# A change to a kernel

A Trainium2 kernel in raw Bass. Each change is traced through the code before it is run; then its result is given, and at the end why.

## The inputs

From the reference program:

~~~python
kernel_name = 'mk_macaron_d1_jaxref_r4_3ccc56'
~~~

The reference program's inputs, by name, type and shape:

~~~text
L0_attn_x: float32 [8, 512, 256]
L0_attn_wq_w: float32 [256, 256]
L0_attn_wk_w: float32 [256, 256]
L0_attn_wv_w: float32 [256, 256]
L0_attn_q_norm_w: float32 [256]
L0_attn_k_norm_w: float32 [256]
L0_attn_alpha_w: float32 [1, 16384]
L0_attn_theta_w: float32 [1, 16384]
L0_attn_eta_w: float32 [1, 16384]
L0_attn_mem_w0: float32 [512, 256]
L0_attn_mem_w1: float32 [256, 512]
L0_attn_mem_ln_w: float32 [256]
L0_ffn_router_w: float32 [256, 8]
L0_ffn_router_b: float32 [8]
L0_ffn_sw1: float32 [256, 512]
L0_ffn_sb1: float32 [512]
L0_ffn_sw2: float32 [512, 256]
L0_ffn_sb2: float32 [256]
L0_ffn_rw1: float32 [8, 256, 512]
L0_ffn_rb1: float32 [8, 512]
L0_ffn_rw2: float32 [8, 512, 256]
L0_ffn_rb2: float32 [8, 256]
~~~

## The kernel

This version passes the check below. Parts that the changes do not touch are left out, as marked.

~~~python
import concourse.bass as bass
from concourse import mybir
from collections import namedtuple
from contextlib import ExitStack
B, S, D = 8, 512, 256
CH = 64
NM = S // CH
NT = B * CH // 128
TOK = NT * 128
I = 512
E = 8
NU = E + 1
DC, IC = D // 128, I // 128
B_LOW = 32
B_K = B_LOW + NU
WE = DC * I + IC * D
MEMW = IC * D + DC * I + D
SX = 64.0
SW = 64.0
SH = 16.0
SK = 16.0
LN_EPS, RMS_EPS = 1e-5, 1e-6
H_SCALE = 0.5 * SH / (SK * SW)
# ... lines 24 to 26 left out
C_RB = C_B1 + NU * IC
# ... lines 28 to 32 left out
C_KN = C_AW + 3 * D
C_QN = C_KN + D
# ... lines 35 to 38 left out
        self.sem, self.per = sem, per
    def at(self, occurrence, k=None):
        return occurrence * self.per + (self.per if k is None else k)
def macaron_kernel(nc, x_in, w_experts, w_attn, mem_in, consts_in, out):
# ... lines 43 to 46 left out
    with ctx:
        def sb(name, shape, dt=F):
            return ctx.enter_context(nc.sbuf_tensor(name, shape, dt))
        def ev(name, per=1):
            return Event(ctx.enter_context(nc.semaphore(name)), per)
# ... lines 52 to 58 left out
        xt = sb("xt", [128, 2, NT, D])
        fx_hi = sb("fx_hi", [128, 2, DC, TOK], H)
        fx_lo = sb("fx_lo", [128, 2, DC, TOK], H)
        gel = sb("gel", [128, IC, TOK])
        hh = sb("hh", [128, 2, IC, TOK], H)
        hl = sb("hl", [128, 2, IC, TOK], H)
        mem = sb("mem", [128, MEMW])
        sur = sb("sur", [128, MEMW])
        w1n = sb("w1n", [128, DC, I])
        reg_a = sb("reg_a", [128, MEMW])
# ... lines 69 to 73 left out
        kn = sb("kn", [128, NT, D])
        kv = sb("kv", [128, NT, D])
        hp = sb("hp", [128, NT, I])
# ... lines 77 to 90 left out
        knb, qnb = cst[:, C_KN:C_KN + D], cst[:, C_QN:C_QN + D]
        rb = cst[:, C_RB:C_RB + E]
        rev = cst[:, C_REV:C_REV + E]
        b2 = sur[:, 0:D]
# ... lines 95 to 99 left out
        tnh = reg_a[:, 0:NT * I].rearrange("p (j i) -> p j i", j=NT)
        ht_hi, ht_lo = parts(reg_a[:, 0:IC * TOK], IC, TOK)
        grad = reg_a
        sp = reg_b[:, :].rearrange("p (j i) -> p j i", j=NT)
        dz = sp
        xna, yn = reg_c, reg_c
        gy = reg_d
        reg_b4 = reg_b[:, 0:NT * D].rearrange("p (j d) -> p j d", j=NT)
        def xnf(M):
            return reg_d if isinstance(M, int) and M < 2 else reg_b4
        ax_hi, ax_lo = parts(reg_e[:, :], DC, TOK)
        pr = reg_e[:, :].rearrange("p (j d) -> p j d", j=NT)
# ... lines 112 to 114 left out
        w1_hi, w1_lo = parts(reg_d[:, :, :].rearrange("p j d -> p (j d)"), IC, D)
        tnh_q = hp
        junk = reg_f[:, 0, 0:D]
        mem_w1t = mem[:, 0:IC * D].rearrange("p (c d) -> p c d", c=IC)
        mem_w0t = mem[:, IC * D:IC * D + DC * I].rearrange("p (c i) -> p c i", c=DC)
        mem_ln = mem[:, IC * D + DC * I:MEMW]
# ... lines 121 to 127 left out
        gate_in, gate_tanh, gate = col(NT + 2), col(NT + 2), col(NT + 2)
        k_ms, k_ms_eps, k_r = col(NT), col(NT), col(NT)
        y_ms, y_ms_eps, y_r, y_rs, theta_r = (col(NT) for _ in range(5))
# ... lines 131 to 138 left out
        ps_s = [bank(f"ps_s{i}") for i in range(4)]
        Place = namedtuple("Place", "hi lo t_banks q_banks tanh silu q qt_banks")
        usual_place = Place(ax_hi, ax_lo, ps_s[0:2], ps_s[0:2], tnh_q[:, :, 0:D], sp[:, :, 0:D], kn[:, :, :],
                            ps_s[2:4])
        first_place = Place(hh[:, 0, 0:DC, :], hl[:, 0, 0:DC, :], ps_y, ps_y, gel[:, :, D:2 * D], gel[:, :, 0:D],
                            kv[:, :, :], ps_h)
        def place(a):
            return first_place if isinstance(a, int) and a == NM else usual_place
        def tanh_z(a):
            return gel[:, :, :] if isinstance(a, int) and a == NM - 1 else tnh
        c_in, c_rest = ev("constants_loaded", 16), ev("more_constants_loaded", 16)
        mem_ld = ev("memory_loaded", 16)
        stage_ld = [ev(f"stage{i}_loaded", 16) for i in range(2)]
        x_ld = ev("x_loaded", 16)
        x_st = ev("x_stored", 16)
# ... lines 154 to 161 left out
        mm1_ps = ev("hidden_in_psum", IC)
        gelu_ok, hid_hi, hid_lo = ev("gelu_done", IC), ev("hidden_hi", IC), ev("hidden_lo", IC)
# ... lines 164 to 181 left out
        k_ok, kv_ok = ev("k_done", NT), ev("k_minus_v")
        kt_ps, kt_h, kt_ok = ev("kT_in_psum", DC), ev("kT_hi", DC), ev("kT_lo", DC)
        z_ps, z_th, h_ok = ev("z_in_psum", NT), ev("z_tanh", NT), ev("hidden_mem", NT)
        d2_ok = ev("silu_derivative", 2)
# ... lines 186 to 192 stand in the diff
        dln_ps, dln_ok = ev("dln_in_psum"), ev("dln_copied")
        dyt_ps, dyt_ok = ev("dyT_in_psum", DC), ev("dyT_copied", DC)
        dh_ps, dz_ok = ev("dh_in_psum", NT), ev("dz_done", NT)
        dw_ps, dw_ok, dw_sq = ev("dW_in_psum", 4), ev("dW_copied", 4), ev("grad_squares", 5)
# ... lines 197 to 202 stand in the diff
        block = ctx.enter_context(nc.Block())
        @block.sync
        def _(sp_eng):
            eng = sp_eng
            def load_x(M, src):
                eng.dma_start(xt[:, M % 2, :, :].rearrange("p j d -> p (j d)"), src)\
                   .then_inc(x_ld.sem, 16)
            eng.dma_start(xt[:, 0, :, :].rearrange("p j d -> p (j d)"), x_in[:, 0, :]).then_inc(x_ld.sem, 16)
# ... lines 211 to 214 left out
            eng.dma_start(mem[:, :], mem_in).then_inc(mem_ld.sem, 16)
# ... lines 216 to 223 left out
            def store(M, dst):
                eng.wait_ge(acc_ok.sem, acc_ok.at(NU * M + E))
                eng.wait_ge(b_ok.sem, b_ok.at(M))
                eng.dma_start(dst, xt[:, M % 2, :, :].rearrange("p j d -> p (j d)"))\
# ... lines 228 to 244 left out
        def _(pool):
# ... lines 246 to 249 left out
            pool.memset(unscale, 1.0 / (SH * SW)).then_inc(pool_c.sem, 1)
            pool.wait_ge(pool_c.sem, pool_c.at(0))
            def ln_rstd(n, occ):
                pool.wait_ge(ln_mv[n].sem, ln_mv[n].at(occ))
                pool.tensor_tensor(var_eps[n], mv[:, n, :, 1], ln_eps, ALU.add)\
                    .then_inc(ln_ve[n].sem, 1)
                pool.wait_ge(ln_ve[n].sem, ln_ve[n].at(occ))
                pool.tensor_tensor(rstd[n], var_eps[n], neg_half, ALU.pow).then_inc(ln_rs[n].sem, 1)
            def rms_inv(ms, ms_eps, r, have, mid, done, occ):
                pool.wait_ge(have.sem, have.at(occ))
                pool.tensor_tensor(ms_eps, ms, rms_eps, ALU.add).then_inc(mid.sem, 1)
                pool.wait_ge(mid.sem, mid.at(occ))
# ... lines 262 to 264 left out
            def y_rms(a):
                rms_inv(y_ms, y_ms_eps, y_r, y_sq, y_ve, y_ri, a)
                pool.wait_ge(y_ri.sem, y_ri.at(a, 1))
                pool.tensor_tensor(y_rs, y_r, unscale, ALU.mult).then_inc(y_ri.sem, 1)
            def ln_grad(a):
                pool.wait_ge(bw.sem, bw.at(a, 2))
                theta = gate[:, 0:NT].unsqueeze(2).to_broadcast([128, NT, D])
                for n, (dst, x, y, op) in enumerate(((gy[:, :, :], kv[:, :, :], theta, ALU.mult),
                                                     (gy[:, :, :], gy[:, :, :], yn[:, :, :], ALU.mult),
                                                     (gy[:, 0:2, :], gy[:, 0:2, :], gy[:, 2:4, :], ALU.add),
                                                     (gy[:, 0, :], gy[:, 0, :], gy[:, 1, :], ALU.add))):
# ... lines 276 to 278 left out
            def scan(a, next_tile=None, after_y=None):
# ... lines 280 to 285 left out
                pool.tensor_tensor(theta_r, y_r, gate[:, 0:NT], ALU.mult).then_inc(tr_ok.sem, 1)
# ... lines 287 to 290 left out
                pool.tensor_tensor(waited[4], rms_eps[:, 0:1], rms_eps[:, 0:1], ALU.add)
                pool.partition_all_reduce(nrm_all, nrm_sum, 128, bass.bass_isa.ReduceOp.add).then_inc(n_sum.sem, 1)
# ... lines 293 to 311 left out
        def _(pe):
# ... lines 313 to 319 left out
            def mm1(M, e):
                u = NU * M + e
                for c in range(IC):
                    if not (isinstance(M, int) and M == 0 and e == 0 and c < 2):
                        pe.wait_ge(gelu_ok.sem, gelu_ok.at(u, c - 1))
                    pairs = []
                    for dc in range(DC):
                        w = slice(dc * I + c * 128, dc * I + (c + 1) * 128)
# ... lines 328 to 330 left out
            def mm2(M, e):
                u = NU * M + e
                pe.wait_ge(hid_lo.sem, hid_lo.at(u))
                for b in range(2):
                    if not (isinstance(M, int) and M == 0 and e == 0):
                        pe.wait_ge(acc_ok.sem, acc_ok.at(u - 1, b + 1))
                    for j in (2 * b, 2 * b + 1):
                        pairs = []
                        for c in range(IC):
                            w = slice(DC * I + c * D, DC * I + (c + 1) * D)
                            t = slice(j * 128, (j + 1) * 128)
# ... lines 342 to 351 left out
            def ln_t(n, occ, *guards):
                src, banks = (xnf(occ), ps_s[2:4]) if n == 0 else (xna, place(occ).t_banks)
                transposes(src, banks, ln_tp[n], (ln_xn[n], ln_xn[n].at(occ)), *guards)
            def router(M, *guards):
                guard((ln_lo[0], ln_lo[0].at(M)), *guards)
                for j in range(NT):
                    t = slice(j * 128, (j + 1) * 128)
                    pairs = []
                    for c in range(DC):
                        w = slice(c * E, (c + 1) * E)
# ... lines 362 to 383 left out
            def project(a, first, width, where, ax_hi, ax_lo, *guards):
                guard((ln_lo[1], ln_lo[1].at(a)), *guards)
                for j in range(NT):
                    t = slice(j * 128, (j + 1) * 128)
                    pairs = []
                    for c in range(DC):
                        w = slice(first + c * width, first + (c + 1) * width)
                        pairs += [(ax_hi[:, c, t], wa_hi[:, w]), (ax_hi[:, c, t], wa_lo[:, w]),
                                  (ax_lo[:, c, t], wa_hi[:, w])]
                    products(where(j), pairs).then_inc(p_ps.sem, 1)
# ... lines 394 to 401 left out
            def z(a, *guards):
                guard((kt_ok, kt_ok.at(a)), *guards)
                for j in range(NT):
                    t = slice(j * 128, (j + 1) * 128)
                    pairs = []
                    for c in range(DC):
                        pairs += [(kt_hi[:, c, t], w0_hi[:, c, :]), (kt_hi[:, c, t], w0_lo[:, c, :]),
                                  (kt_lo[:, c, t], w0_hi[:, c, :])]
                    products(ps_s[j][:, :], pairs).then_inc(z_ps.sem, 1)
# ... lines 411 to 421 left out
            def y(a):
                guard((ht_ok, ht_ok.at(a)))
                for b in range(2):
                    for j in (2 * b, 2 * b + 1):
                        t = slice(j * 128, (j + 1) * 128)
                        pairs = []
                        for c in range(IC):
                            pairs += [(ht_hi[:, c, t], w1_hi[:, c, :]), (ht_hi[:, c, t], w1_lo[:, c, :]),
                                      (ht_lo[:, c, t], w1_hi[:, c, :])]
                        last = products(ps_s[b][:, (j % 2) * D:(j % 2 + 1) * D], pairs)
                    last.then_inc(y_ps.sem, 1)
            def dln_dyt(a):
                transposes(pr, ps_s[2:4], dyt_ps, (dy_ok, dy_ok.at(a)))
                guard((gy_ok, gy_ok.at(a)), (w1_ok, w1_ok.at(a)))
                products(ps_s[0][:, 0:D], [(ones, gy[:, 0, :])]).then_inc(dln_ps.sem, 1)
            def dh(a):
                guard((dyt_ok, dyt_ok.at(a)), (dln_ok, dln_ok.at(a)))
                for j in range(NT):
                    t = slice(j * 128, (j + 1) * 128)
                    products(ps_s[j][:, :], [(dyt[:, c, t], w1n[:, c, :]) for c in range(DC)])\
                        .then_inc(dh_ps.sem, 1)
            def dw1(a):
                guard((dz_ok, dz_ok.at(a)))
                for b in range(2):
                    for c in (2 * b, 2 * b + 1):
                        last = products(ps_s[b][:, (c % 2) * D:(c % 2 + 1) * D],
                                        [(hp[:, j, c * 128:(c + 1) * 128], pr[:, j, :]) for j in range(NT)])
                    last.then_inc(dw_ps.sem, 1)
            def dw0(a):
                for c in range(DC):
                    products(ps_s[2 + c][:, :],
                             [(kn[:, j, c * 128:(c + 1) * 128], dz[:, j, :]) for j in range(NT)])\
                        .then_inc(dw_ps.sem, 1)
            def w1_natural(a, *guards):
                guard((mem_ok, mem_ok.at(a)), *guards)
                for dc in range(DC):
                    for c in range(IC):
# ... lines 459 to 461 left out
            def experts(M, fill, first=False):
# ... lines 463 to 466 left out
                for e in range(NU):
# ... lines 468 to 471 left out
                    for step in fill.get(2 * e, ()):
                        step()
                    mm2(M, e)
                    for step in fill.get(2 * e + 1, ()):
                        step()
            def scan_fill(a, M, more=True):
                fill = {
# ... lines 479 to 485 left out
                    12: [lambda: w1_natural(a, (y_n, y_n.at(a)))],
# ... lines 487 to 490 left out
                if not more:
                    fill[13] = [lambda: dln_dyt(a), lambda: dh(a)]
                    fill[14], fill[15] = fill[15], []
                if more:
                    fill[8] = [lambda: ln_t(0, M + 1, (h_ok, h_ok.at(a)))]
                    fill[9] = [lambda: h_t(a, (ln_lo[0], ln_lo[0].at(M + 1)))]
                    fill[11] = [lambda: router(M + 1, (g_th, g_th.at(a)))]
                    fill[13] = [lambda: guard((lg_v, lg_v.at(M + 1, 1))), lambda: dln_dyt(a)]
                return fill
# ... lines 500 to 521 left out
            w1_natural(a, (y_n, y_n.at(a)))
# ... lines 523 to 533 left out
            def apply_fill(M):
                steps = apply_steps(M + 1)
                return {2: [steps[0], lambda: weights_t(M)], 4: steps[1:2],
                        5: [lambda: biases(M, (p_s, p_s.at(M + 1)))], 6: steps[2:3],
                        8: [lambda: guard((b_ok, b_ok.at(M))), steps[3]], 10: steps[4:5],
# ... lines 539 to 544 left out
        def _(act):
            act.dma_start(cst[:, 0:C_BLK], consts_in[:, 0:C_BLK]).then_inc(c_in.sem, 16)
            def copy(dst, src, scale=1.0):
                return act.activation(dst, src, ACT.Copy, scale=scale)
            def split_weights(k):
                act.wait_ge(stage_ld[k % 2].sem, stage_ld[k % 2].at(k // 2))
                if k < NU:
                    copy(we_hi[:, k, :], stage[k % 2], SW).then_inc(w_hi.sem, 1)
                else:
                    copy(wa_hi[:, :], stage[k % 2][:, 0:3 * DC * D], SW).then_inc(w_hi.sem, 1)
            def hidden(M, e):
                u = NU * M + e
                first = isinstance(M, int) and M == 0 and e == 0
                def high(c):
                    if c == 0 and not (isinstance(M, int) and M == 0 and e < 2):
                        act.wait_ge(mm2_ps.sem, mm2_ps.at(u - (1 if e == 0 else 2)))
                    act.wait_ge(gelu_ok.sem, gelu_ok.at(u, c + 1))
                    copy(hh[:, e % 2, c, :], gel[:, c, :], SH).then_inc(hid_hi.sem, 1)
                for c in range(IC):
# ... lines 564 to 566 left out
                    act.activation(gel[:, c, :], ps_h[c % 2][:, :], ACT.Gelu, scale=1.0 / (SX * SW),
                                   bias=cst[:, C_B1 + e * IC + c:C_B1 + e * IC + c + 1])\
# ... lines 569 to 571 left out
                high(IC - 1)
            def ln_high(n, occ):
                dst, banks = (fx_hi[:, occ % 2, :, :], ps_s[2:4]) if n == 0 else (place(occ).hi, place(occ).t_banks)
                for c in range(DC):
                    act.wait_ge(ln_tp[n].sem, ln_tp[n].at(occ, c + 1))
                    copy(dst[:, c, :], banks[c][:, :], SX).then_inc(ln_hi[n].sem, 1)
# ... lines 578 to 580 left out
            def weights_t(M):
                act.wait_ge(wt_ps.sem, wt_ps.at(M))
                copy(wgt_t.rearrange("u j t -> u (j t)"), ps_s[3][0:B_K, :]).then_inc(wt_ok.sem, 1)
            def gates(a):
                act.wait_ge(g_ps.sem, g_ps.at(a))
                act.activation(gate_tanh[:, 0:NT], ps_s[2][:, 0:NT], ACT.Tanh, scale=0.5).then_inc(g_th.sem, 1)
                act.activation(gate_tanh[:, NT:NT + 2], ps_s[2][:, NT:NT + 2], ACT.Tanh, scale=0.5 / B)\
                   .then_inc(g_th.sem, 1)
            def project(a, width, where, ready, dst, silu):
                for j in range(NT):
                    act.wait_ge(p_ps.sem, p_ps.at(a, ready(j)))
                    act.activation(dst[:, j, 0:width], where(j), ACT.Tanh, scale=0.5 / (SX * SW))\
                       .then_inc(p_th.sem, 1)
                for j in range(NT):
                    act.wait_ge(p_s.sem, p_s.at(a, j + 1))
                    act.wait_ge(p_sq.sem, p_sq.at(a, j))
                    act.activation(junk, silu[:, j, 0:D], ACT.Square, scale=1.0 / (2 * SX * SW * D ** 0.5),
                                   accum_out=k_ms[:, j:j + 1]).then_inc(p_sq.sem, 1)
            def project_kv(a):
                project(a, 2 * D, lambda j: ps_s[j][:, :], lambda j: j + 1, tnh, sp)
            def project_q(a):
                at = place(a)
                project(a, D, lambda j: at.q_banks[j // 2][:, (j % 2) * D:(j % 2 + 1) * D],
                        lambda j: 2 * (j // 2) + 2, at.tanh, at.silu)
            def k_t(a):
                act.wait_ge(p_sq.sem, p_sq.at(a))
                for c in range(DC):
                    act.wait_ge(kt_ps.sem, kt_ps.at(a, c + 1))
                    copy(kt_hi[:, c, :], place(a).qt_banks[c][:, :], SK).then_inc(kt_h.sem, 1)
            def z(a):
                for j in range(NT):
                    act.wait_ge(z_ps.sem, z_ps.at(a, j + 1))
                    act.activation(tanh_z(a)[:, j, :], ps_s[j][:, :], ACT.Tanh, scale=0.5 / (SK * SW))\
                       .then_inc(z_th.sem, 1)
            def h_t(a):
                if not (isinstance(a, int) and a == NM - 1):
                    act.wait_ge(d2_ok.sem, d2_ok.at(a))
                for c in range(IC):
                    act.wait_ge(ht_ps.sem, ht_ps.at(a, c + 1))
                    copy(ht_hi[:, c, :], ps_s[c][:, :], H_SCALE).then_inc(ht_h.sem, 1)
            def h_high(a):
                for c in range(IC):
                    act.wait_ge(h_ok.sem, h_ok.at(a, c + 1))
                    copy(ht_hi[:, c, :], hp[:, c, :], H_SCALE).then_inc(ht_h.sem, 1)
            def y(a):
                for j in range(NT):
                    act.wait_ge(y_ps.sem, y_ps.at(a, j // 2 + 1))
                    act.wait_ge(y_sq.sem, y_sq.at(a, j))
                    act.activation(junk, ps_s[j // 2][:, (j % 2) * D:(j % 2 + 1) * D], ACT.Square,
                                   scale=1.0 / (SH * SW * D ** 0.5), accum_out=y_ms[:, j:j + 1]).then_inc(y_sq.sem, 1)
            def y_norm(a):
                act.wait_ge(y_ri.sem, y_ri.at(a))
                for j in range(NT):
                    copy(yn[:, j, :], ps_s[j // 2][:, (j % 2) * D:(j % 2 + 1) * D], y_rs[:, j:j + 1])\
                        .then_inc(y_n.sem, 1)
            def dyt_copy(a):
                for c in range(DC):
                    act.wait_ge(dyt_ps.sem, dyt_ps.at(a, c + 1))
                    copy(dyt[:, c, :], ps_s[2 + c][:, :]).then_inc(dyt_ok.sem, 1)
                act.wait_ge(dln_ps.sem, dln_ps.at(a))
                copy(grad[:, IC * D + DC * I:MEMW], ps_s[0][:, 0:D]).then_inc(dln_ok.sem, 1)
            def dw(a, banks=range(4)):
# ... lines 643 to 651 stand in the diff
                                       accum_out=nrm[:, 4:5]).then_inc(dw_sq.sem, 1)
            def w1_natural(a):
                for c in range(DC):
# ... lines 655 to 662 stand in the diff
                for e in range(NU):
                    if e < NU - 1:
                        hidden(M, e + 1)
                    if e in prep:
                        split_weights(e + 2)
                    for step in fill.get(2 * e, ()):
                        step()
                    for step in fill.get(2 * e + 1, ()):
                        step()
            def scan_fill(a, M, more=True, after_update=True):
                fill = {
# ... lines 674 to 678 left out
                    10: [lambda: y(a), lambda: gates(a), lambda: y_norm(a)],
# ... lines 680 to 683 left out
                if not more:
                    fill[14], fill[15] = fill[15], []
                if after_update:
                    fill[4].insert(0, lambda: memory_high(a))
                if more:
                    fill[8] = [lambda: ln_high(0, M + 1)]
                    fill[13] = [lambda: router_exp(M + 1), lambda: dyt_copy(a)]
# ... lines 691 to 697 stand in the diff
            ln_high(0, 0)
            split_weights(0)
            router_exp(0)
            split_weights(1)
            def biases_high():
                act.wait_ge(b2_ld.sem, b2_ld.at(0))
                copy(b2p[0:B_K, :], b2[0:B_K, :], SW).then_inc(b2_h.sem, 1)
            experts(0, {2: [lambda: weights_t(0), biases_high], 8: [lambda: ln_high(0, 1)],
                        10: [lambda: router_exp(1)]}, prep=range(NU - 1))
            memory_high(0)
            experts(1, scan_fill(0, 1, after_update=False))
            with act.Fori(2, NM - 1) as M:
                experts(M, scan_fill(M - 1, M))
            experts(NM - 1, scan_fill(NM - 2, NM - 1, more=False))
            a = NM - 1
            memory_high(a)
            ln_high(1, a)
            project_kv(a)
            k_t(a)
            z(a)
            h_t(a)
            y(a)
            gates(a)
            y_norm(a)
# ... lines 722 to 728 left out
            memory_high(NM)
            for step in apply_steps(NM)[3:]:
                step()
            ln_high(0, NM)
            router_exp(NM)
# ... lines 734 to 740 stand in the diff
        @block.vector
        def _(dve):
            def low(dst, src, hi, scale):
                return dve.scalar_tensor_tensor(dst, src, scale, hi, ALU.mult, ALU.subtract)
            def over_d(c):
                return c.unsqueeze(2).to_broadcast([128, NT, D])
            def over_tiles(row, n=D):
                return row.unsqueeze(1).to_broadcast([128, NT, n])
            def split_weights(k):
                dve.wait_ge(w_hi.sem, w_hi.at(k))
                if k < NU:
                    low(we_lo[:, k, :], stage[k % 2], we_hi[:, k, :], SW).then_inc(w_lo.sem, 1)
                else:
                    low(wa_lo[:, :], stage[k % 2][:, 0:3 * DC * D], wa_hi[:, :], SW).then_inc(w_lo.sem, 1)
            def hidden(M, e):
                u = NU * M + e
                for c in range(IC):
                    dve.wait_ge(hid_hi.sem, hid_hi.at(u, c + 1))
                    low(hl[:, e % 2, c, :], gel[:, c, :], hh[:, e % 2, c, :], SH).then_inc(hid_lo.sem, 1)
            def accumulate(M, e):
# ... lines 761 to 767 left out
                for b in range(2):
                    dve.wait_ge(mm2_ps.sem, mm2_ps.at(u, b + 1))
                    for j in (2 * b, 2 * b + 1):
                        w = wacc[:, M % 2, j, e:e + 1] if e < E else 0.5 / (SH * SW)
                        x = xt[:, M % 2, j, :]
                        last = dve.scalar_tensor_tensor(x, ps_y[b][:, (j % 2) * D:(j % 2 + 1) * D], w, x,
                                                        ALU.mult, ALU.add)
                    last.then_inc(acc_ok.sem, 1)
            def layer_norm(n, occ, *waits):
                dst = xnf(occ) if n == 0 else xna
                for event, value in waits:
                    dve.wait_ge(event.sem, value)
                dve.memset(waited[2 * n], 0.0)
                for j in range(NT):
                    dve.bn_stats(stats[:, n, j, :], xt[:, occ % 2, j, :]).then_inc(ln_st[n].sem, 1)
                dve.wait_ge(ln_st[n].sem, ln_st[n].at(occ))
                dve.memset(waited[2 * n + 1], 0.0)
                for j in range(NT):
                    dve.bn_aggr(mv[:, n, j, :], stats[:, n, j, :]).then_inc(ln_mv[n].sem, 1)
                dve.wait_ge(ln_rs[n].sem, ln_rs[n].at(occ))
                for j in range(NT):
                    dve.tensor_scalar(dst[:, j, :], xt[:, occ % 2, j, :], mv[:, n, j, 0:1],
                                      rstd[n][:, j:j + 1], ALU.subtract, ALU.mult).then_inc(ln_xn[n].sem, 1)
            def ln_low(n, occ):
                f_lo, f_hi = fx_lo[:, occ % 2, :, :], fx_hi[:, occ % 2, :, :]
                at = place(occ)
                dst, hi, banks = (f_lo, f_hi, ps_s[2:4]) if n == 0 else (at.lo, at.hi, at.t_banks)
                for c in range(DC):
                    dve.wait_ge(ln_hi[n].sem, ln_hi[n].at(occ, c + 1))
                    low(dst[:, c, :], banks[c][:, :], hi[:, c, :], SX).then_inc(ln_lo[n].sem, 1)
            def logits(M):
                dve.wait_ge(lg_ps.sem, lg_ps.at(M))
                dve.scalar_tensor_tensor(lg[:, 0, :, :], ps_s[2][:, 0:NT * E].rearrange("p (j e) -> p j e", j=NT),
                                         1.0 / (SX * SW), over_tiles(rb, E), ALU.mult, ALU.add)\
                   .then_inc(lg_v.sem, 1)
            def router(M):
# ... lines 804 to 816 left out
                step(dve.tensor_reduce(tot, lg[:, 2, :, :], AX.X, ALU.add))
                step(dve.reciprocal(inv, tot))
                step(dve.tensor_tensor(prob, lg[:, 2, :, :], over_e(inv), ALU.mult))
                def first_of_largest(values, chosen):
                    step(dve.tensor_reduce(top, values, AX.X, ALU.max))
                    step(dve.tensor_tensor(eq, values, over_e(top), ALU.is_equal))
                    step(dve.tensor_tensor(order, eq, over_tiles(rev, E), ALU.mult))
# ... lines 824 to 826 left out
                step(dve.scalar_tensor_tensor(rest, s1, -4.0, prob, ALU.mult, ALU.add))
                first_of_largest(rest, s2)
                step(dve.tensor_tensor(s1, s1, s2, ALU.add))
                step(dve.scalar_tensor_tensor(rest, prob, SX, s1, ALU.mult, ALU.mult))
                step(dve.tensor_scalar(wgt[:, :, 0:E], rest, 1.0, None, ALU.mult))
                dve.tensor_scalar(wgt[:, :, B_LOW:B_LOW + E], rest, 1.0, None, ALU.mult)
                dve.tensor_tensor(wgt[:, :, NU:NU + E], rest, wgt[:, :, 0:E], ALU.subtract)
                dve.scalar_tensor_tensor(wacc[:, M % 2, :, :], prob, 0.5 / (SH * SW), s1, ALU.mult, ALU.mult)\
                   .then_inc(lg_v.sem, 1)
            def biases(M):
                dve.wait_ge(acc_ok.sem, acc_ok.at(NU * M + 2))
                for b in range(2):
                    dve.wait_ge(b_ps.sem, b_ps.at(M, b + 1))
                    x = xt[:, M % 2, 2 * b:2 * b + 2, :].rearrange("p j d -> p (j d)")
                    dve.scalar_tensor_tensor(x, ps_s[b][:, :], 0.5 / (SX * SW), x, ALU.mult, ALU.add)\
                       .then_inc(b_ok.sem, 1)
            def gate_dots(a):
# ... lines 844 to 849 left out
                products = [pr, *(sp[:, k:k + 2, :].rearrange("p a (b d) -> p (a b) d", b=2) for k in (0, 2))]
                for g in range(3):
                    dst = gate_in if g == 0 else gate_dot[:, g * NT:(g + 1) * NT]
                    for j in range(NT):
                        last = dve.tensor_tensor_reduce(out=products[g][:, j, :], in0=xna[:, j, :], in1=aw[:, g, :],
                                                        scale=1.0, scalar=0.0, op0=ALU.mult, op1=ALU.add,
                                                        accum_out=dst[:, j:j + 1])
                step(last)
                step(dve.tensor_reduce(gate_in[:, NT:NT + 1], gate_dot[:, NT:2 * NT], AX.X, ALU.add))
                step(dve.tensor_reduce(gate_in[:, NT + 1:NT + 2], gate_dot[:, 2 * NT:3 * NT], AX.X, ALU.add))
            def gates(a):
                dve.wait_ge(g_th.sem, g_th.at(a))
                dve.tensor_scalar(gate[:, :], gate_tanh[:, :], 0.5, 0.5, ALU.mult, ALU.add).then_inc(g_ok.sem, 1)
                dve.wait_ge(g_ok.sem, g_ok.at(a, 1))
                dve.tensor_scalar(gate[:, NT:NT + 1], gate_tanh[:, NT:NT + 1], -0.5, 0.5, ALU.mult, ALU.add)\
                   .then_inc(g_ok.sem, 1)
            def project(a, width, where, weight, with_v, src, silu, dst, before_norm=()):
                for j in range(NT):
                    dve.wait_ge(p_th.sem, p_th.at(a, j + 1) if with_v else p_th.at(a, 2 * (j // 2) + 2))
                    dve.scalar_tensor_tensor(silu[:, j, 0:width], src[:, j, 0:width], 1.0, where(j),
                                             ALU.add, ALU.mult).then_inc(p_s.sem, 1)
                for step in before_norm:
                    step()
                dve.wait_ge(p_r.sem, p_r.at(a))
                dve.wait_ge(p_s.sem, p_s.at(a))
                for j in range(NT):
                    dve.scalar_tensor_tensor(dst[:, j, :], silu[:, j, 0:D], k_r[:, j:j + 1], weight,
                                             ALU.mult, ALU.mult).then_inc(k_ok.sem, 1)
            def project_kv(a, before_norm=()):
                project(a, 2 * D, lambda j: ps_s[j][:, :], knb, True, tnh, sp, kn, before_norm)
                dve.wait_ge(k_ok.sem, k_ok.at(a))
                dve.scalar_tensor_tensor(kv[:, :, :], sp[:, :, D:2 * D], -0.5 / (SX * SW), kn[:, :, :],
                                         ALU.mult, ALU.add).then_inc(kv_ok.sem, 1)
            def project_q(a):
                at = place(a)
                project(a, D, lambda j: at.q_banks[j // 2][:, (j % 2) * D:(j % 2 + 1) * D], qnb, False,
                        at.tanh, at.silu, at.q)
            def z(a):
                for j in range(NT):
                    dve.wait_ge(z_th.sem, z_th.at(a, j + 1))
                    dve.scalar_tensor_tensor(hp[:, j, :], tanh_z(a)[:, j, :], 1.0, ps_s[j][:, :], ALU.add, ALU.mult)\
                       .then_inc(h_ok.sem, 1)
            def k_low(a):
                for c in range(DC):
                    dve.wait_ge(kt_h.sem, kt_h.at(a, c + 1))
                    low(kt_lo[:, c, :], place(a).qt_banks[c][:, :], kt_hi[:, c, :], SK).then_inc(kt_ok.sem, 1)
            def h_low(a, transposed=False):
                if transposed:
                    dve.wait_ge(h_ok.sem, h_ok.at(a))
                for c in range(IC):
                    dve.wait_ge(ht_h.sem, ht_h.at(a, c + 1))
                    low(ht_lo[:, c, :], hp[:, c, :] if transposed else ps_s[c][:, :], ht_hi[:, c, :], H_SCALE)\
                        .then_inc(ht_ok.sem, 1)
            def memory_low(occ):
                for n, (dst, src, hi) in enumerate(((w0_lo, mem_w0t, w0_hi), (w1_lo, mem_w1t, w1_hi))):
                    dve.wait_ge(mem_hi.sem, mem_hi.at(occ, n + 1))
                    low(dst, src, hi, SW).then_inc(mem_lo.sem, 1)
            def derivative(a):
                dve.wait_ge(h_ok.sem, h_ok.at(a))
                tnh = tanh_z(a)
                dve.scalar_tensor_tensor(d2[:, :, :], tnh[:, :, :], 1.0, hp[:, :, :], ALU.subtract, ALU.mult)\
                   .then_inc(d2_ok.sem, 1)
                dve.wait_ge(d2_ok.sem, d2_ok.at(a, 1))
                dve.scalar_tensor_tensor(d2[:, :, :], d2[:, :, :], -0.5 / (SK * SW), tnh[:, :, :], ALU.mult, ALU.add)\
                   .then_inc(d2_ok.sem, 1)
            def step_of(event, occ, first=0):
                k = [first]
                def step(ins):
                    k[0] += 1
                    ins.then_inc(event.sem, 1)
                    dve.wait_ge(event.sem, event.at(occ, k[0]))
                return step
            def backward(a):
                dve.wait_ge(y_n.sem, y_n.at(a))
                step = step_of(bw, a)
                step(dve.tensor_tensor(pr, yn[:, :, :], over_tiles(mem_ln), ALU.mult))
                step(dve.tensor_tensor(kv[:, :, :], pr, kv[:, :, :], ALU.add))
                dve.wait_ge(tr_ok.sem, tr_ok.at(a))
                for j in range(NT):
                    last = dve.scalar_tensor_tensor(pr[:, j, :], kv[:, j, :], theta_r[:, j:j + 1], mem_ln,
                                                    ALU.mult, ALU.mult)
                step(last)
                for j in range(NT):
                    last = dve.tensor_tensor_reduce(out=reg_b4[:, j, :], in0=pr[:, j, :], in1=yn[:, j, :], scale=1.0,
                                                    scalar=0.0, op0=ALU.mult, op1=ALU.add, accum_out=dot[:, j:j + 1])
                step(last)
                step(dve.tensor_scalar(dot_neg, dot, -1.0 / D, None, ALU.mult))
# ... lines 937 to 948 stand in the diff
                for j in range(NT):
                    dve.wait_ge(dh_ps.sem, dh_ps.at(a, j + 1))
                    dve.scalar_tensor_tensor(dz[:, j, :], d2[:, j, :], 1.0, ps_s[j][:, :], ALU.add, ALU.mult)\
                       .then_inc(dz_ok.sem, 1)
# ... lines 953 to 959 stand in the diff
                dve.wait_ge(clip.sem, clip.at(a, 1))
                dve.reciprocal(inv, total).then_inc(clip.sem, 1)
# ... lines 962 to 974 stand in the diff
                    if e < NU - 1:
                        hidden(M, e + 1)
                    if e in prep:
                        split_weights(e + 2)
                    for step in fill.get(2 * e, ()):
                        step()
                    accumulate(M, e)
                    for step in fill.get(2 * e + 1, ()):
                        step()
            def attn_ln(a):
                return lambda: layer_norm(1, a, (acc_ok, acc_ok.at(NU * a + E)), (b_ok, b_ok.at(a)))
            def scan_fill(a, M, more=True, after_update=True):
                fill = {
# ... lines 988 to 991 left out
                    6: [lambda: k_low(a)],
                    7: [lambda: z(a)],
                    8: [lambda: derivative(a)],
                    9: [lambda: h_low(a), lambda: gate_dots(a)],
                    11: [lambda: gates(a), lambda: backward(a)],
                    14: [lambda: dz_step(a)],
                    17: [lambda: norm_sum(a)],
# ... lines 999 to 1008 stand in the diff
                    fill[8] = [lambda: ln_low(0, M + 1), lambda: derivative(a)]
                    fill[12] = [lambda: logits(M + 1)]
                    fill[13] = [lambda: router(M + 1)]
# ... lines 1012 to 1018 stand in the diff
            for k in (E, B_LOW + E):
                dve.memset(wgt[:, :, k:k + 1], SX).then_inc(ones_col.sem, 1)
            dve.wait_ge(ones_col.sem, ones_col.at(0))
            dve.wait_ge(rw_h.sem, rw_h.at(0))
            low(rw_lo[:, :], cst[:, C_RW:C_RW + DC * E], rw_hi[:, :], SW).then_inc(rw_l.sem, 1)
            layer_norm(0, 0, (x_ld, x_ld.at(0)))
# ... lines 1025 to 1029 left out
            def biases_low():
                dve.wait_ge(b2_h.sem, b2_h.at(0))
                low(b2p[B_LOW:B_K, :], b2[B_LOW:B_K, :], b2p[B_LOW:B_K, :], SW).then_inc(b2_l.sem, 1)
            experts(0, {3: [biases_low], 5: [lambda: biases(0)], 6: [lambda: layer_norm(0, 1, (x_ld, x_ld.at(1)))],
# ... lines 1034 to 1036 left out
            dve.memset(sur[:, :], 0.0).then_inc(mem_ok.sem, 1)
            memory_low(0)
            dve.wait_ge(c_rest.sem, c_rest.at(0))
            dve.tensor_scalar(cst[:, C_KN:C_KN + 2 * D], cst[:, C_KN:C_KN + 2 * D], 0.5 / (SX * SW), None,
                              ALU.mult).then_inc(nscale.sem, 1)
            dve.wait_ge(nscale.sem, nscale.at(0))
            experts(1, scan_fill(0, 1, after_update=False))
            with dve.Fori(2, NM - 1) as M:
                experts(M, scan_fill(M - 1, M))
# ... lines 1046 to 1052 stand in the diff
            h_low(a)
            gate_dots(a)
            derivative(a)
            gates(a)
            backward(a)
# ... lines 1058 to 1066 stand in the diff
                step()
            layer_norm(0, NM, (x_att, x_att.at(0)))
            ln_low(0, NM)
            logits(NM)
            router(NM)
# ... lines 1072 to 1079 stand in the diff
def kernel(**inputs):
    import numpy as np
    import concourse.bacc as bacc
# ... lines 1083 to 1097 left out
    mem = np.concatenate([by_rows(w1.T), by_rows(w0.T), on_all(get("attn_mem_ln_w"))], 1)
    f32 = x.dtype
    p = np.arange(128)
    b1 = np.concatenate([get("ffn_rb1"), get("ffn_sb1")[None]]).reshape(NU * IC, 128).T
# ... lines 1102 to 1109 left out
    arrays = {"x_in": x, "w_experts": w_experts, "w_attn": w_attn, "mem_in": mem,
# ... lines 1111 to 1119 left out
~~~

## The check

Each version is built for the chip and then run in the instruction-level simulator with its race detector on. The run must end, and the outputs must be finite and agree with the reference within bounds. A version can fail by a data race, a semaphore race, a deadlock, NaN or inf, wrong values, a read of memory that it has not written, or a refusal by the build. The simulator fills memory that was never written with NaN and refuses most reads of bytes that still belong to an earlier tile.

## Change 1, to the kernel above

~~~diff
--- before.py
+++ after.py
@@ -186,7 +186,8 @@
         ht_ps, ht_h, ht_ok = ev("hT_in_psum", IC), ev("hT_hi", IC), ev("hT_lo", IC)
         y_ps, y_sq, y_ve, y_ri = ev("y_in_psum", 2), ev("y_mean_square", NT), ev("y_ms_eps"), ev("y_rms_inv", 2)
         y_n = ev("y_normalised", NT)
-        pred_v = ev("memory_out", 2)
+        pred_v = ev("memory_out", NT)
+        q_add = ev("queries_added")
         x_att = ev("attention_added")
         tr_ok, bw, dy_ok = ev("theta_over_rms"), ev("backward_steps", 5), ev("dy_done", NT)
         gy_ok = ev("ln_grad_steps", 4)
@@ -197,6 +198,7 @@
         n_v, n_sum, n_rt = ev("norm_partial"), ev("norm_summed"), ev("norm_root")
         clip = ev("clip_steps", 4)
         sur_ok = ev("surprise_updated")
+        fin, fin_w = ev("final_decay", 2), ev("final_memory", 2)
         mem_hi, mem_lo = ev("memory_hi", 2), ev("memory_lo", 2)
         mem_ok = ev("memory_in_place")
         w1_ps, w1_ok = ev("w1_in_psum", DC), ev("w1_copied", DC)
@@ -643,9 +645,9 @@
                 for b in banks:
                     scale = 0.5 / (SK * SW) if b < 2 else 0.5
                     act.wait_ge(dw_ps.sem, dw_ps.at(a, b + 1))
-                    copy(grad[:, b * 512:(b + 1) * 512], ps_s[b][:, :], scale).then_inc(dw_ok.sem, 1)
                     act.activation(d2[:, b, :], ps_s[b][:, :], ACT.Square, scale=scale,
                                    accum_out=nrm[:, b:b + 1]).then_inc(dw_sq.sem, 1)
+                    copy(grad[:, b * 512:(b + 1) * 512], ps_s[b][:, :], scale).then_inc(dw_ok.sem, 1)
                     if b == 0:
                         act.wait_ge(dln_ok.sem, dln_ok.at(a))
                         act.activation(junk, grad[:, IC * D + DC * I:MEMW], ACT.Square, scale=128.0 ** -0.5,
@@ -655,8 +657,14 @@
                     act.wait_ge(w1_ps.sem, w1_ps.at(a, c + 1))
                     copy(w1n[:, c, :], ps_s[c][:, :]).then_inc(w1_ok.sem, 1)
             def memory_high(occ):
-                act.wait_ge(mem_ok.sem, mem_ok.at(occ))
+                final = isinstance(occ, int) and occ == NM
+                if final:
+                    act.wait_ge(fin_w.sem, fin_w.at(0, 1))
+                else:
+                    act.wait_ge(mem_ok.sem, mem_ok.at(occ))
                 copy(w0_hi, mem_w0t, SW).then_inc(mem_hi.sem, 1)
+                if final:
+                    act.wait_ge(fin_w.sem, fin_w.at(0))
                 copy(w1_hi, mem_w1t, SW).then_inc(mem_hi.sem, 1)
             def experts(M, fill, prep=()):
                 hidden(M, 0)
@@ -691,7 +699,7 @@
                 return fill
             def apply_steps(a):
                 return [lambda: ln_high(1, a), lambda: project_q(a), lambda: k_t(a), lambda: z(a),
-                        lambda: h_high(a), lambda: y(a), lambda: y_norm(a)]
+                        lambda: h_high(a), lambda: y(a)]
             act.wait_ge(c_in.sem, c_in.at(0))
             copy(ident_h[:, :], ident).then_inc(id_h.sem, 1)
             copy(rw_hi[:, :], cst[:, C_RW:C_RW + DC * E], SW).then_inc(rw_h.sem, 1)
@@ -734,7 +742,7 @@
             with act.Fori(NM, 2 * NM - 1) as M:
                 steps = apply_steps(M + 1)
                 experts(M, {2: [steps[0], lambda: weights_t(M)], 4: steps[1:2], 6: steps[2:3],
-                            8: steps[3:5], 10: steps[5:7],
+                            8: steps[3:5], 10: steps[5:6],
                             14: [lambda: ln_high(0, M + 1)], 15: [lambda: router_exp(M + 1)]})
             M = 2 * NM - 1
             experts(M, {2: [lambda: weights_t(M)]})
@@ -937,12 +945,17 @@
                 for j in range(NT):
                     dve.scalar_tensor_tensor(pr[:, j, :], yn[:, j, :], dot_neg[:, j:j + 1], pr[:, j, :],
                                              ALU.mult, ALU.add).then_inc(dy_ok.sem, 1)
+            def add_q(a):
+                dve.wait_ge(k_ok.sem, k_ok.at(a))
+                x = xt[:, a % 2, :, :]
+                dve.tensor_tensor(x, x, place(a).q, ALU.add).then_inc(q_add.sem, 1)
             def output_y(a):
-                dve.wait_ge(y_n.sem, y_n.at(a))
-                dve.tensor_tensor(pr, yn[:, :, :], over_tiles(mem_ln), ALU.mult).then_inc(pred_v.sem, 1)
-                dve.wait_ge(pred_v.sem, pred_v.at(a - NM, 1))
-                dve.tensor_tensor(pr, pr, place(a).q, ALU.add).then_inc(pred_v.sem, 1)
+                dve.wait_ge(y_ri.sem, y_ri.at(a))
+                for j in range(NT):
+                    dve.scalar_tensor_tensor(pr[:, j, :], ps_s[j // 2][:, (j % 2) * D:(j % 2 + 1) * D],
+                                             y_rs[:, j:j + 1], mem_ln, ALU.mult, ALU.mult).then_inc(pred_v.sem, 1)
                 dve.wait_ge(pred_v.sem, pred_v.at(a - NM))
+                dve.wait_ge(q_add.sem, q_add.at(a - NM))
                 x = xt[:, a % 2, :, :]
                 dve.tensor_tensor(x, x, pr, ALU.add).then_inc(x_att.sem, 1)
             def dz_step(a):
@@ -953,7 +966,7 @@
             def norm_sum(a):
                 dve.wait_ge(dw_sq.sem, dw_sq.at(a))
                 dve.tensor_reduce(nrm_sum, nrm, AX.X, ALU.add).then_inc(n_v.sem, 1)
-            def update(a):
+            def clipping(a):
                 dve.wait_ge(n_rt.sem, n_rt.at(a))
                 total, inv, lim = nrm_c
                 dve.tensor_scalar(total, nrm_root, GRAD, 1e-6, ALU.mult, ALU.add).then_inc(clip.sem, 1)
@@ -962,13 +975,28 @@
                 dve.wait_ge(clip.sem, clip.at(a, 2))
                 dve.tensor_scalar(lim, inv, 1.0, -GRAD, ALU.min, ALU.mult).then_inc(clip.sem, 1)
                 dve.wait_ge(clip.sem, clip.at(a, 3))
+                return lim
+            def clip_gradients(a):
+                lim = clipping(a)
                 dve.tensor_scalar(grad[:, :], grad[:, :], lim, None, ALU.mult).then_inc(clip.sem, 1)
+            def move_memory(a):
                 dve.wait_ge(clip.sem, clip.at(a))
                 dve.scalar_tensor_tensor(sur[:, :], sur[:, :], gate[:, NT + 1:NT + 2], grad[:, :], ALU.mult, ALU.add)\
                    .then_inc(sur_ok.sem, 1)
                 dve.wait_ge(sur_ok.sem, sur_ok.at(a))
                 dve.scalar_tensor_tensor(mem[:, :], mem[:, :], gate[:, NT:NT + 1], sur[:, :], ALU.mult, ALU.add)\
                    .then_inc(mem_ok.sem, 1)
+            def final_decay():
+                dve.tensor_scalar(sur[:, :], sur[:, :], gate[:, NT + 1:NT + 2], None, ALU.mult).then_inc(fin.sem, 1)
+                dve.wait_ge(fin.sem, fin.at(0, 1))
+                dve.scalar_tensor_tensor(mem[:, :], mem[:, :], gate[:, NT:NT + 1], sur[:, :], ALU.mult, ALU.add)\
+                   .then_inc(fin.sem, 1)
+            def final_update(a):
+                lim = clipping(a)
+                dve.wait_ge(fin.sem, fin.at(0))
+                for part in (slice(IC * D, MEMW), slice(0, IC * D)):
+                    dve.scalar_tensor_tensor(mem[:, part], grad[:, part], lim, mem[:, part], ALU.mult, ALU.add)\
+                       .then_inc(fin_w.sem, 1)
             def experts(M, fill, prep=()):
                 hidden(M, 0)
                 for e in range(NU):
@@ -999,10 +1027,8 @@
                 }
                 if not more:
                     fill[13], fill[14] = fill[14], []
-                    fill[16] = fill[17] + [lambda: update(a)]
-                    fill[17] = []
                 if after_update:
-                    fill[3] = [lambda: update(a - 1)]
+                    fill[3] = [lambda: clip_gradients(a - 1), lambda: move_memory(a - 1)]
                     fill[5].append(lambda: memory_low(a))
                 if more:
                     fill[6].append(lambda: layer_norm(0, M + 1, (x_ld, x_ld.at(M + 1))))
@@ -1012,7 +1038,8 @@
                 return fill
             def apply_steps(a):
                 return [lambda: layer_norm(1, a, (x_ld, x_ld.at(a))), lambda: ln_low(1, a), lambda: project_q(a),
-                        lambda: k_low(a), lambda: z(a), lambda: h_low(a, transposed=True), lambda: output_y(a)]
+                        lambda: k_low(a), lambda: z(a), lambda: h_low(a, transposed=True), lambda: add_q(a),
+                        lambda: output_y(a)]
             dve.wait_ge(c_in.sem, c_in.at(0))
             dve.memset(wgt[:, :, :], 0.0).then_inc(ones_col.sem, 1)
             dve.wait_ge(ones_col.sem, ones_col.at(0, 1))
@@ -1046,7 +1073,9 @@
             experts(NM - 1, scan_fill(NM - 2, NM - 1, more=False))
             a = NM - 1
             attn_ln(a)()
+            clip_gradients(a - 1)
             ln_low(1, a)
+            move_memory(a - 1)
             project_kv(a, before_norm=[lambda: memory_low(a)])
             k_low(a)
             z(a)
@@ -1058,9 +1087,11 @@
             layer_norm(1, NM, (x_ld, x_ld.at(NM)), (dy_ok, dy_ok.at(a)), (gy_ok, gy_ok.at(a, 2)))
             dz_step(a)
             ln_low(1, NM)
+            dve.wait_ge(w1_ok.sem, w1_ok.at(a))
+            final_decay()
             project_q(NM)
             norm_sum(a)
-            update(a)
+            final_update(a)
             k_low(NM)
             memory_low(NM)
             for step in apply_steps(NM)[4:]:
@@ -1072,8 +1103,8 @@
             with dve.Fori(NM, 2 * NM - 1) as M:
                 steps = apply_steps(M + 1)
                 experts(M, {0: steps[0:1], 2: steps[1:2], 4: steps[2:3], 5: [lambda: biases(M)], 6: steps[3:4],
-                            8: steps[4:6],
-                            11: [steps[6], lambda: layer_norm(0, M + 1, (x_att, x_att.at(M + 1 - NM)))],
+                            8: steps[4:6], 9: steps[6:7],
+                            11: [steps[7], lambda: layer_norm(0, M + 1, (x_att, x_att.at(M + 1 - NM)))],
                             14: [lambda: ln_low(0, M + 1)], 15: [lambda: logits(M + 1), lambda: router(M + 1)]})
             M = 2 * NM - 1
             experts(M, {5: [lambda: biases(M)]})
~~~

### Trace

1. Hunks in order.
- Events: `pred_v` goes from 2 to NT per occurrence. `q_add`, `fin` (2) and `fin_w` (2) are new.
- ACT `dw`: the Square into `d2` now precedes the copy into `grad`. Banks `ps_s[b]`, semaphores `dw_sq` and `dw_ok`.
- ACT `memory_high`: for `occ == NM` it waits on `fin_w` 1, then 2. Otherwise it waits on `mem_ok` as before.
- ACT `apply_steps`: `y_norm` is dropped, and the loop slice becomes `steps[5:6]`.
- DVE `add_q`/`output_y`: q is added to `xt` separately. `output_y` reads `ps_s[0:2]` directly with `y_rs` and `mem_ln`.
- DVE `update` is split into `clipping`, `clip_gradients` and `move_memory`. `final_decay` and `final_update` are new, on `sur`, `mem` and `grad`.
- DVE `scan_fill`: for `more=False` the `update(a)` in slot 16 is removed. Slot 3 gets both halves.
- DVE `apply_steps`: eight steps, with matching slices.
- DVE after `experts(NM - 1, ...)`: `clip_gradients(a - 1)` goes before `ln_low(1, a)` and `move_memory(a - 1)` after it.
- DVE later: a wait on `w1_ok`, then `final_decay()`; `final_update(a)` replaces `update(a)`.

2. `dw` order. `norm_sum` waits for `dw_sq.at(a)`, and `clipping` waits for `n_rt.at(a)`. The Square's increment for the last bank formerly followed that bank's copy on ACT; now it precedes it. Does anything else order the bank-3 copy before a DVE access to `grad`? In the Fori body, `clip_gradients(a - 1)` sits in slot 3 of the following expert pass, after DVE `hidden(M, 0)` and `hidden(M, 1)`. Those wait on `hid_hi`, which ACT increments later in its stream. The Trainium skill gives ACT as a strict FIFO, so the steady loop looks covered. For `final_update(NM - 1)` the printed waits are only `n_rt`, `clip` and `fin`. ACT's lines 722 to 728 and the producer of `n_rt` are left out, so this stays open: a possible unordered access to `grad[:, 1536:2048]`.

3. `memory_high` counts. `mem_ok` has one increment per occurrence: the DVE memset gives 1, and each memory move gives one more. `at(occ)` is `occ + 1`. So `memory_high(a)` with `a = NM - 1 = 7` is not final (7 is not NM = 8) and waits for `mem_ok >= 8`. The increments needed are the memset and `move_memory(0)` to `move_memory(6)`.

4. Who supplies them, in DVE order? `experts(1, scan_fill(0, 1, after_update=False))` has no move. The Fori runs M = 2..6, so scan a = 1..5 runs `move_memory(0)` to `move_memory(4)`. `experts(7, scan_fill(6, 7, more=False))` has a = 6 with `after_update` true, so slot 3 runs `move_memory(5)`. That makes `mem_ok` 1 + 6 = 7. Formerly slot 16 of this same pass ran `update(6)`, giving 8 before the pass ended. The diff deletes that, so the eighth increment comes from the tail's `move_memory(a - 1)`.

5. The DVE tail with a = 7 is now `attn_ln(a)()`, `clip_gradients(6)`, `ln_low(1, 7)`, `move_memory(6)`, then `project_kv`. `ln_low(1, 7)` begins with `dve.wait_ge(ln_hi[1].sem, ln_hi[1].at(occ, c + 1))`. This needs the first increment of occurrence 7 of `ln_hi[1]`, which `copy(dst[:, c, :], banks[c][:, :], SX).then_inc(ln_hi[n].sem, 1)` in ACT `ln_high(1, 7)` produces.

6. The ACT tail is printed and no hunk touches it: `experts(NM - 1, scan_fill(NM - 2, NM - 1, more=False))`, `a = NM - 1`, `memory_high(a)`, `ln_high(1, a)`, `project_kv(a)`. Is `ln_high(1, 7)` reachable before `memory_high(7)`? No: `memory_high` opens with `act.wait_ge(mem_ok.sem, mem_ok.at(occ))` and needs 8, while the count is 7. ACT's instruction stream stops there.

7. The loop of waits: ACT at `mem_ok >= 8` needs DVE `move_memory(6)`. DVE reaches that only past `ln_low(1, 7)`, which needs ACT `ln_high(1, 7)`, which stands behind ACT's blocked wait. Could the scan of tile 6 have run `ln_high(1, 7)` early? The explicit call in the tail is the one for occurrence 7, and the fill for a = 6 serves the scan of tile 6. Could another writer raise `mem_ok`? The printed increments are the memset and the move only, both on DVE. PE cannot help either: its transposes of `xna` feed `ln_tp[1]`, but the copies remain ACT's. The cycle closes on every schedule.

8. `final_decay`: `mem` and `sur` are DVE writes. PE's earlier reading of `mem` in `w1_natural` is closed by `dve.wait_ge(w1_ok.sem, w1_ok.at(a))`, since `w1_ok` follows both banks' transposes. ACT's reads for tile 7 precede through `mem_hi`, and DVE's own through the `bw` waits in `backward`. `final_update` writes columns 1024 to 2303 first, and ACT copies `mem_w0t` (1024 to 2047) after `fin_w` 1 and `mem_w1t` after 2. Those counts agree.

9. `output_y`: one PSUM input, one per-partition scalar and one SBUF tensor, legal for VectorE. `pred_v` gets four increments per occurrence, matching NT. `y_ri.at(a)` counts the second increment, after `y_rs`. `add_q` waits for `k_ok.at(a)` and increments `q_add` once, waited on as `q_add.at(a - NM)`. The slices `steps[6:7]` and `steps[7]` reach both steps, and `apply_steps(NM)[4:]` includes them. PE's release of `ps_s[0:2]` afterwards lies in omitted lines.

10. Ranking: the missing order around `dw` in the tail is possible and would be met after tile 7's projection. The wait cycle of steps 5 to 7 comes earlier and holds on every schedule. The forecast is a hang at the start of the last scan, with ACT stuck in `memory_high(7)` and DVE in `ln_low(1, 7)`.

Verdict before the run: it deadlocks (chance of passing: 3 in 100).

### Result

The version failed with a data race.

~~~text
RaceCondition: Single-core race (core 0)
READ(reg_a) without proper synchronization with prior op WRITE(reg_a) which is Activation instruction #944, but this READ is only synchronized with Activation instructions through #943.
Prior Instruction I-7887 : ACT Activation out=[dt.float32@reg_a_set+1536:[[2304, 128], [1, 512]]] in=[dt.float32@ps_s3_set:[[512, 128], [1, 512]], 0, 0.5, 0] func=ActivationFunctionType.Copy  update:S[dW_copied]++1
Current Instruction I-10547 : DVE TensorScalarPtr wait:S[clip_steps]>=27 out=[dt.float32@reg_a_set:[[2304, 128], [1, 2304]]] in=[dt.float32@reg_a_set:[[2304, 128], [1, 2304]], dt.float32@sm_set+113:[[128, 128], [1, 1]]] op0=AluOpType.mult reverse0=False op1=AluOpType.bypass reverse1=False apply_transpose=False is_tensor_scalar_addr=False is_scalar_tensor_tensor=False is_tensor_tensor_scan=False negate_second_output=False  update:S[clip_steps]++1
~~~

## Trying a fix

In the message, `clip_steps` >= 27 is 4*6 + 3, so DVE is in the tail's `clip_gradients(6)`. It reads all 2304 columns of `reg_a`, but is ordered only through ACT #943, and ACT #944 is the bank-3 copy at +1536. The swap in `dw` put that copy behind the last `dw_sq` increment, from which `n_rt` follows. Step 2 saw the swap but placed the risk at `final_update`. A wait on all four `dw_ok` increments in `clipping` serves both callers and keeps the swap. Steps 5 to 7 also hold: `mem_ok` is 7 while `memory_high(7)` needs 8. ACT must run `ln_high(1, a)` first, and `memory_high(a)` before `project_kv(a)`, whose `tnh` overwrites `grad`.

~~~diff
--- before.py
+++ after.py
@@ -719,6 +719,6 @@
             experts(NM - 1, scan_fill(NM - 2, NM - 1, more=False))
             a = NM - 1
+            ln_high(1, a)
             memory_high(a)
-            ln_high(1, a)
             project_kv(a)
             k_t(a)
@@ -969,4 +969,5 @@
             def clipping(a):
                 dve.wait_ge(n_rt.sem, n_rt.at(a))
+                dve.wait_ge(dw_ok.sem, dw_ok.at(a))
                 total, inv, lim = nrm_c
                 dve.tensor_scalar(total, nrm_root, GRAD, 1e-6, ALU.mult, ALU.add).then_inc(clip.sem, 1)
~~~

The new wait orders the bank-3 copy before either use of `grad`; ACT issues that copy right after the Square already waited for, so it adds no cycle. With `ln_high(1, 7)` first, DVE can pass `ln_low` and raise `mem_ok` to 8, and the old `tnh` guard remains. The main risk is an omitted PE guard: one that still counts `y_n` for the apply tiles, or one that frees a bank by `dw_sq`. Passing is likely. Chance of passing: 82 in 100.

The patched version passed the check.

The run confirms the two hunks together, not each alone; the patched version was not run on a chip. The patch cures both faults and keeps the swap. The `dw_ok` wait also stands before the small `clipping` steps, which do not touch `grad`. "ACT must run `ln_high(1, a)` first" is too strong: DVE's `move_memory(a - 1)` before `ln_low(1, a)` would also break the cycle. That `n_rt` follows `dw_sq` rests partly on left-out lines.

## Why change 1 failed

The deciding rule is the Trainium skill's big-picture page: engines run in parallel and synchronise only through semaphores. A wait on a compute instruction's increment covers the compute that the same engine issued before it, not the instruction behind it. Before the change each copy into `grad` stood ahead of its Square, so the `dw_sq` wait in `norm_sum` covered both.

A chip has no such order either, so the hazard is real, although the long chain to the read probably lets the copy finish first (not run).

The second fault has its own rule: a wait can end only if the increment it counts does not itself depend on work behind that wait. The deleted slot 16 used to supply that increment before the tail.

The trace in hindsight. Step 2 found the right mechanism and even the right columns, but tested it only in the loop and in `final_update`. Its argument from `hidden` and the `hid_hi` waits is about the Fori body. Step 5 then listed the tail's `clip_gradients(6)` without asking what orders it after ACT's last copy. The printed tail has only `attn_ln(a)()` before it, while `norm_sum` sits in slot 17, after the last `hidden` call.

Step 10 wrongly put the race after tile 7's projection and ranked the hang first. Step 5's own list has the racing read before `ln_low(1, 7)`, where DVE would block.

The wait cycle of steps 3 to 7 recounts correctly, but that hang was never seen in a run, since the race stopped the simulation first. The patched version lacks the cycle, and its wait in `clipping` also covers the `final_update` that step 2 suspected.

To carry over. When a change moves an increment ahead of another instruction on the same engine, list every consumer that relied on the old order, including the unrolled tail calls, and find for each a path of waits that starts at an increment made by the overtaken instruction or by a later compute instruction or drain on its engine. Rank faults by their place in the instruction stream.
